# A change to a kernel

A Trainium2 kernel in Tile for eight cores. Each change is traced through the code before it is run; then its result is given, and at the end why.

## The inputs

From the reference program:

~~~python
kernel_name = 'mk_xattn_ffn_d1_seqx_r2_a79cbe'
~~~

The reference program's inputs, by name, type and shape, before any split over the cores:

~~~text
x: bfloat16 [16, 224, 512]
ctx_768: bfloat16 [16, 750, 384]
L0_xattn_Wq: bfloat16 [512, 512]
L0_xattn_bq: bfloat16 [512]
L0_xattn_Wk: bfloat16 [512, 384]
L0_xattn_bk: bfloat16 [512]
L0_xattn_Wv: bfloat16 [512, 384]
L0_xattn_bv: bfloat16 [512]
L0_xattn_Wo: bfloat16 [512, 512]
L0_xattn_bo: bfloat16 [512]
L0_ffn_w1: bfloat16 [8, 512, 256]
L0_ffn_b1: bfloat16 [8, 256]
L0_ffn_w2: bfloat16 [8, 256, 512]
L0_ffn_b2: bfloat16 [8, 512]
L0_ffn_centroids: bfloat16 [8, 512]
L0_ffn_w_route: bfloat16 [8, 512]
~~~

## The kernel

This version passes the check below.

~~~python
from concourse import mybir
from concourse.masks import make_identity
F32 = mybir.dt.float32
BF = mybir.dt.bfloat16
AF = mybir.ActivationFunctionType
ALU = mybir.AluOpType
CORES = 8
NB = 2
T = 224
TP = 112
D = 512
C = 384
KV = 750
JT = 125
NJ = 6
H = 16
E = 8
SCALE = 1.0 / (32.0 ** 0.5)
EPS = 1e-5
def input_shard_spec():
    s = ("core_a", "core_b", "hbm")
    return {"x": (s, None, None), "ctx_768": (s, None, None)}
def kernel(tc, ins, outs):
    nc = tc.nc
    ins = {k: v[tuple(slice(None) for _ in v.shape)] for k, v in ins.items()}
    out = outs[0][:, :, :]
    x, ctx = ins["x"], ins["ctx_768"]
    Wq, Wk, Wv, Wo = (ins["L0_xattn_W" + c] for c in "qkvo")
    bq, bk, bv, bo = (ins["L0_xattn_b" + c] for c in "qkvo")
    w1, b1, w2, b2 = (ins["L0_ffn_" + c] for c in ("w1", "b1", "w2", "b2"))
    cent, wroute = ins["L0_ffn_centroids"], ins["L0_ffn_w_route"]
    from contextlib import ExitStack
    with ExitStack() as es:
        cp = es.enter_context(tc.sbuf_pool(name="const", bufs=1))
        wk2 = es.enter_context(tc.sbuf_pool(name="work", bufs=2))
        pp = es.enter_context(tc.sbuf_pool(name="probs", bufs=6))
        ps_s = es.enter_context(tc.psum_pool(name="ps_s", bufs=2))
        ps_o = es.enter_context(tc.psum_pool(name="ps_o", bufs=1))
        ps_g = es.enter_context(tc.psum_pool(name="ps_g", bufs=3))
        def gen(shape, dt=F32):
            return ps_g.tile(shape, dt, name="gen", tag="gen")
        xt = [cp.tile([TP, 2, D], BF, name=f"x{b}") for b in range(NB)]
        small = cp.tile([28, 128], BF, name="small")
        rt = cp.tile([2 * E, D], BF, name="rt")
        bo_b = cp.tile([TP, D], BF, name="bo_b")
        b2p = cp.tile([128, D], BF, name="b2p")
        w1s = cp.tile([128, 4, E, 256], BF, name="w1s")
        w2s = cp.tile([128, 16, D], BF, name="w2s")
        WqT = cp.tile([128, 4, D], BF, name="WqT")
        WkT = cp.tile([128, 3, D], BF, name="WkT")
        WvT = cp.tile([128, 3, D], BF, name="WvT")
        WoT = cp.tile([128, 4, D], BF, name="WoT")
        ctxT = [cp.tile([128, 3, 752], BF, name=f"ctxT{b}") for b in range(NB)]
        for b in range(NB):
            nc.scalar.dma_start(out=xt[b][:], in_=x[b].rearrange("(t p) d -> p t d", p=TP))
        nc.gpsimd.dma_start(out=small[0:4, :], in_=bq.rearrange("(m p) -> m p", p=128))
        nc.gpsimd.dma_start(out=small[4:8, :], in_=bk.rearrange("(m p) -> m p", p=128))
        nc.gpsimd.dma_start(out=small[8:12, :], in_=bv.rearrange("(m p) -> m p", p=128))
        nc.gpsimd.dma_start(out=small[12:28, :], in_=b1.rearrange("e (h p) -> (e h) p", p=128))
        nc.gpsimd.dma_start(out=rt[0:E, :], in_=cent)
        nc.gpsimd.dma_start(out=rt[E:2 * E, :], in_=wroute)
        nc.gpsimd.dma_start(out=bo_b[:], in_=bo.rearrange("(o d) -> o d", o=1).to_broadcast([TP, D]))
        ctx_f = ctx.rearrange("b s c -> (b s) c")
        off = [0, 2]
        nc.sync.dma_start_transpose(out=WkT[:], in_=Wk)
        nc.sync.dma_start_transpose(out=ctxT[0][:], in_=ctx_f[0:752, :])
        nc.sync.dma_start_transpose(out=WqT[:], in_=Wq)
        nc.sync.dma_start_transpose(out=WvT[:], in_=Wv)
        nc.sync.dma_start_transpose(out=ctxT[1][:], in_=ctx_f[748:1500, :])
        nc.sync.dma_start_transpose(out=WoT[:], in_=Wo)
        ident = cp.tile([128, 128], BF, name="ident")
        make_identity(nc, ident[:])
        nc.gpsimd.memset(b2p[:], 0.0)
        nc.gpsimd.dma_start(out=b2p[0:E, :], in_=b2)
        for e in range(E):
            nc.gpsimd.dma_start(out=w1s[:, :, e, :], in_=w1[e].rearrange("(k p) h -> p k h", p=128))
        nc.gpsimd.dma_start(out=w2s[:], in_=w2.rearrange("e (h p) d -> p (e h) d", p=128))
        Vaug = [cp.tile([JT, NJ, H, 33], BF, name=f"V{b}") for b in range(NB)]
        for b in range(NB):
            nc.gpsimd.memset(Vaug[b][:, :, :, 32:33], 1.0)
        cols = cp.tile([128, 28], F32, name="cols")
        pt = gen([128, 28], BF)
        nc.tensor.transpose(pt[:], small[:], ident[:28, :28])
        nc.vector.tensor_copy(cols[:], pt[:])
        mhalf = cp.tile([128, 1], F32, name="mhalf")
        nc.gpsimd.memset(mhalf[:], -0.5)
        def rsqrt(ap, n):
            nc.gpsimd.tensor_tensor(ap, ap, mhalf[:n, :], ALU.pow)
        csq = cp.tile([E, D], F32, name="csq")
        cn = cp.tile([E, 1], F32, name="cn")
        nc.vector.tensor_tensor(csq[:], rt[0:E, :], rt[0:E, :], ALU.mult)
        nc.vector.reduce_sum(cn[:], csq[:], axis=mybir.AxisListType.X)
        nc.vector.tensor_scalar(cn[:], cn[:], 1e-24, None, ALU.max)
        rsqrt(cn[:], E)
        nc.vector.tensor_scalar(rt[0:E, :], rt[0:E, :], cn[:], None, ALU.mult)
        wr = cp.tile([128, 4, 16], BF, name="wr")
        pr = gen([128, 4, 16], BF)
        for k in range(4):
            nc.tensor.transpose(pr[:, k, :], rt[:, k * 128:(k + 1) * 128], ident[:16, :16])
        nc.vector.tensor_copy(wr[:], pr[:])
        def layernorm(src, dst, tag):
            st = wk2.tile([TP, 6], F32, name="st", tag="st" + tag)
            mv = wk2.tile([TP, 2], F32, name="mv", tag="mv" + tag)
            rs = wk2.tile([TP, 1], F32, name="rs", tag="rs" + tag)
            nc.vector.bn_stats(st[:], src)
            nc.vector.bn_aggr(mv[:], st[:])
            nc.vector.tensor_scalar(rs[:], mv[:, 1:2], EPS, None, ALU.add)
            rsqrt(rs[:], TP)
            nc.vector.tensor_scalar(dst, src, mv[:, 0:1], rs[:], ALU.subtract, ALU.mult)
            return mv, rs
        xb = [cp.tile([TP, 2, D], F32, name=f"xb{b}") for b in range(NB)]
        xnT = [cp.tile([128, 4, T], BF, name=f"xnT{b}") for b in range(NB)]
        QT = [cp.tile([128, 4, T], BF, name=f"QT{b}") for b in range(NB)]
        KT = [cp.tile([128, 4, KV], BF, name=f"KT{b}") for b in range(NB)]
        def transposes(src, dstT, t, n=4):
            p = gen([128, n, TP], BF)
            for k in range(n):
                nc.tensor.transpose(p[:, k, :], src[:, k * 128:(k + 1) * 128], ident[:TP, :TP])
            return p
        def ln1(b):
            for t in range(2):
                xn = wk2.tile([TP, D], BF, name="xn", tag="xn")
                layernorm(xt[b][:, t, :], xn[:], "1")
                p = transposes(xn, xnT[b], t)
                nc.vector.tensor_copy(xnT[b][:, :, t * TP:(t + 1) * TP], p[:])
                nc.gpsimd.tensor_tensor(xb[b][:, t, :], xt[b][:, t, :], bo_b[:], ALU.add)
        def qproj(b):
            for m2 in range(2):
                p = gen([128, 2, T])
                for i in range(2):
                    m = m2 * 2 + i
                    for k in range(4):
                        nc.tensor.matmul(p[:, i, :], lhsT=WqT[:, k, m * 128:(m + 1) * 128],
                                         rhs=xnT[b][:, k, :], start=(k == 0), stop=(k == 3))
                nc.vector.tensor_tensor(
                    QT[b][:, m2 * 2:m2 * 2 + 2, :], p[:],
                    cols[:, m2 * 2:m2 * 2 + 2].unsqueeze(2).to_broadcast([128, 2, T]), ALU.add)
        def kproj(b, g):
            for h in range(2):
                p = gen([128, 375])
                for k in range(3):
                    nc.tensor.matmul(p[:], lhsT=WkT[:, k, g * 128:(g + 1) * 128],
                                     rhs=ctxT[b][:, k, off[b] + h * 375:off[b] + (h + 1) * 375],
                                     start=(k == 0), stop=(k == 2))
                nc.vector.tensor_scalar(KT[b][:, g, h * 375:(h + 1) * 375], p[:],
                                        cols[:, 4 + g:5 + g], None, ALU.add)
        def vproj(b, j):
            p = gen([JT, D])
            for k in range(3):
                nc.tensor.matmul(p[:], lhsT=ctxT[b][:, k, off[b] + j * JT:off[b] + (j + 1) * JT],
                                 rhs=WvT[:, k, :], start=(k == 0), stop=(k == 2))
            nc.vector.tensor_copy(Vaug[b][:, j, :, 0:32], p[:].rearrange("p (h d) -> p h d", d=32))
        attn = [cp.tile([128, 2, D], BF, name=f"attn{b}") for b in range(NB)]
        def attention(b, g):
            o = ps_o.tile([128, 2, 4, 33], F32, name="o", tag="o")
            first = True
            for r in range(3):
                pts = []
                for half in range(2):
                    s = ps_s.tile([JT, 2, 512], F32, name="s", tag="s")
                    pts.append(s)
                for jj in range(2):
                    j = r * 2 + jj
                    for hh in range(4):
                        nc.tensor.matmul(pts[hh // 2][:, hh % 2, jj * T:(jj + 1) * T],
                                         lhsT=KT[b][32 * hh:32 * hh + 32, g, j * JT:(j + 1) * JT],
                                         rhs=QT[b][32 * hh:32 * hh + 32, g, :],
                                         start=True, stop=True)
                pbs = []
                for half in range(2):
                    pb = pp.tile([JT, 2, 2, T], BF, name="pb", tag="pb")
                    nc.scalar.activation(
                        pb[:], pts[half][:, :, 0:2 * T].rearrange("p h (j t) -> p h j t", t=T),
                        AF.Exp, scale=SCALE)
                    pbs.append(pb)
                for half in range(2):
                    for h2 in range(2):
                        hh = half * 2 + h2
                        for jj in range(2):
                            j = r * 2 + jj
                            for qt in range(2):
                                nc.tensor.matmul(o[:, qt, hh, :],
                                                 lhsT=pbs[half][:, h2, jj, qt * 96:qt * 96 + 128],
                                                 rhs=Vaug[b][:, j, g * 4 + hh, :],
                                                 start=first, stop=(j == NJ - 1), skip_group_check=True)
                                first = False
            rc = wk2.tile([128, 2, 4], F32, name="rc", tag="rc")
            nc.vector.reciprocal(rc[:], o[:, :, :, 32])
            nc.vector.tensor_tensor(
                attn[b][:, :, g * 128:(g + 1) * 128].rearrange("p q (h d) -> p q h d", d=32),
                o[:, :, :, 0:32], rc[:].unsqueeze(3).to_broadcast([128, 2, 4, 32]), ALU.mult)
        attnT = [cp.tile([128, 4, T], BF, name=f"attnT{b}") for b in range(NB)]
        x1 = [cp.tile([TP, 2, D], F32, name=f"x1{b}") for b in range(NB)]
        x1nT = [cp.tile([128, 4, T], BF, name=f"x1nT{b}") for b in range(NB)]
        gp = [cp.tile([TP, 2, 128], BF, name=f"gp{b}") for b in range(NB)]
        gB = [cp.tile([128, E, T], BF, name=f"gB{b}") for b in range(NB)]
        gT = [cp.tile([128, T], BF, name=f"gT{b}") for b in range(NB)]
        pre = [cp.tile([128, 16, T], BF, name=f"pre{b}") for b in range(NB)]
        hid = pre
        mine = cp.tile([TP, 4, D], BF, name="mine")
        every = cp.tile([TP, CORES, 4, D], BF, name="every")
        for b in range(NB):
            nc.gpsimd.memset(gp[b][:], 0.0)
        def post_attn(b):
            for g in range(4):
                p = gen([128, 2, 128], BF)
                for qt in range(2):
                    nc.tensor.transpose(p[:, qt, :], attn[b][:, qt, g * 128:(g + 1) * 128], ident[:])
                nc.vector.tensor_scalar(attnT[b][:, g, 0:128], p[:, 0, :], cols[:, 8 + g:9 + g], None, ALU.add)
                nc.vector.tensor_scalar(attnT[b][:, g, 128:T], p[:, 1, 32:128], cols[:, 8 + g:9 + g], None, ALU.add)
            for t in range(2):
                p = gen([TP, D])
                for g in range(4):
                    nc.tensor.matmul(p[:], lhsT=attnT[b][:, g, t * TP:(t + 1) * TP], rhs=WoT[:, g, :],
                                     start=(g == 0), stop=(g == 3))
                nc.vector.tensor_tensor(x1[b][:, t, :], p[:], xb[b][:, t, :], ALU.add)
                xn = wk2.tile([TP, D], BF, name="x1n", tag="x1n")
                mv, rs = layernorm(x1[b][:, t, :], xn[:], "2")
                p = transposes(xn, x1nT[b], t)
                nc.vector.tensor_copy(x1nT[b][:, :, t * TP:(t + 1) * TP], p[:])
                pl = gen([TP, 16])
                for k in range(4):
                    nc.tensor.matmul(pl[:], lhsT=x1nT[b][:, k, t * TP:(t + 1) * TP], rhs=wr[:, k, :],
                                     start=(k == 0), stop=(k == 3))
                lg = wk2.tile([TP, 16], F32, name="lg", tag="lg")
                nc.vector.tensor_copy(lg[:], pl[:])
                inv = wk2.tile([TP, 1], F32, name="inv", tag="inv")
                nc.vector.tensor_tensor(inv[:], rs[:], rs[:], ALU.mult)
                nc.vector.tensor_scalar(inv[:], inv[:], mv[:, 1:2], float(D), ALU.mult, ALU.mult)
                nc.vector.tensor_scalar(inv[:], inv[:], 1e-24, None, ALU.max)
                rsqrt(inv[:], TP)
                l8 = wk2.tile([TP, E], F32, name="l8", tag="l8")
                nc.vector.scalar_tensor_tensor(l8[:], lg[:, 0:E], inv[:], lg[:, E:16], ALU.mult, ALU.add)
                m8 = wk2.tile([TP, E], F32, name="m8", tag="m8")
                nc.vector.max(m8[:], l8[:])
                lm = wk2.tile([TP, E], F32, name="lm", tag="lm")
                nc.vector.tensor_scalar(lm[:], l8[:], m8[:, 0:1], None, ALU.subtract)
                ex = wk2.tile([TP, E], F32, name="ex", tag="ex")
                nc.scalar.activation(ex[:], lm[:], AF.Exp)
                gm = wk2.tile([TP, E], F32, name="gm", tag="gm")
                sm = wk2.tile([TP, 1], F32, name="sm", tag="sm")
                nc.vector.scalar_tensor_tensor(gm[:], l8[:], m8[:, 1:2], ex[:], ALU.is_ge, ALU.mult, accum_out=sm[:])
                nc.vector.reciprocal(sm[:], sm[:])
                nc.vector.tensor_scalar(gp[b][:, t, 0:E], gm[:], sm[:], None, ALU.mult)
                p = gen([128, TP], BF)
                nc.tensor.transpose(p[:], gp[b][:, t, :], ident[:TP, :TP])
                nc.vector.tensor_copy(gT[b][:, t * TP:(t + 1) * TP], p[:])
                for e4 in range(2):
                    p = gen([128, 4, TP])
                    for e in range(4):
                        nc.tensor.matmul(p[:, e, :], lhsT=gp[b][:, t, e4 * 4 + e:e4 * 4 + e + 1].to_broadcast([TP, 128]),
                                         rhs=ident[:TP, :TP], start=True, stop=True)
                    nc.vector.tensor_copy(gB[b][:, e4 * 4:e4 * 4 + 4, t * TP:(t + 1) * TP], p[:])
        def ffn1(b):
            for e in range(E):
                p = gen([128, 2, T])
                for h in range(2):
                    for k in range(4):
                        nc.tensor.matmul(p[:, h, :], lhsT=w1s[:, k, e, h * 128:(h + 1) * 128], rhs=x1nT[b][:, k, :],
                                         start=(k == 0), stop=(k == 3))
                nc.vector.tensor_tensor(
                    pre[b][:, 2 * e:2 * e + 2, :], p[:],
                    cols[:, 12 + 2 * e:14 + 2 * e].unsqueeze(2).to_broadcast([128, 2, T]), ALU.add)
        def gelu(b, n=2):
            for q in range(16 // n):
                nc.scalar.activation(hid[b][:, q * n:(q + 1) * n, :], pre[b][:, q * n:(q + 1) * n, :], AF.Gelu)
            for e in range(E):
                nc.vector.tensor_tensor(hid[b][:, 2 * e:2 * e + 2, :], hid[b][:, 2 * e:2 * e + 2, :],
                                        gB[b][:, e:e + 1, :].to_broadcast([128, 2, T]), ALU.mult)
        def ffn2(b):
            for t in range(2):
                p = gen([TP, D])
                nc.tensor.matmul(p[:], lhsT=gT[b][:, t * TP:(t + 1) * TP], rhs=b2p[:], start=True, stop=False)
                for k in range(16):
                    nc.tensor.matmul(p[:], lhsT=hid[b][:, k, t * TP:(t + 1) * TP], rhs=w2s[:, k, :],
                                     start=False, stop=(k == 15))
                nc.vector.tensor_tensor(mine[:, b * 2 + t, :], p[:], x1[b][:, t, :], ALU.add)
        ln1(0)
        qproj(0)
        kproj(0, 0)
        for j in range(NJ):
            vproj(0, j)
        for g in range(4):
            attention(0, g)
            if g < 3:
                kproj(0, g + 1)
        ln1(1)
        qproj(1)
        kproj(1, 0)
        for j in range(NJ):
            vproj(1, j)
        for g in range(4):
            attention(1, g)
            if g < 3:
                kproj(1, g + 1)
        post_attn(0)
        ffn1(0)
        post_attn(1)
        gelu(0)
        ffn2(0)
        ffn1(1)
        gelu(1)
        ffn2(1)
        with tc.collective(replica_groups=[list(range(8))], shared_outs=[every[:]], sems=1) as cc:
            (recv,) = cc.sems
            cc.remote_dma_broadcast_einops(every[:], mine[:], remote_sem=recv, repeat="R p q d -> S p R q d")
            cc.wait_inc(recv, 16, acquire=[every[:]])
        nc.sync.dma_start(out=out.rearrange("(r b) (t p) d -> p r (b t) d", b=2, p=TP), in_=every[:])
~~~

## The check

Each version is built for the chip and then run in the instruction-level simulator with its race detector on. The run must end, and the outputs must be finite and agree with the reference within bounds. A version can fail by a data race, a semaphore race, a deadlock, NaN or inf, wrong values, a read of memory that it has not written, or a refusal by the build. The simulator fills memory that was never written with NaN and refuses most reads of bytes that still belong to an earlier tile. Tile gives a tile its slot at its first write; tiles of one tag take their slots in the order in which the code first writes them, while other ready work may be reordered; a deadlock over slots is found when the kernel is built.

## Change 1, to the kernel above

~~~diff
--- before.py
+++ after.py
@@ -1,4 +1,6 @@
+import math
 from concourse import mybir
+from concourse.libnrt import PhysicalAddress, get_dma_mask_from_physical, logical_to_physical_core_id
 from concourse.masks import make_identity
 F32 = mybir.dt.float32
 BF = mybir.dt.bfloat16
@@ -33,7 +35,7 @@
     with ExitStack() as es:
         cp = es.enter_context(tc.sbuf_pool(name="const", bufs=1))
         wk2 = es.enter_context(tc.sbuf_pool(name="work", bufs=2))
-        pp = es.enter_context(tc.sbuf_pool(name="probs", bufs=6))
+        pp = es.enter_context(tc.sbuf_pool(name="probs", bufs=4))
         ps_s = es.enter_context(tc.psum_pool(name="ps_s", bufs=2))
         ps_o = es.enter_context(tc.psum_pool(name="ps_o", bufs=1))
         ps_g = es.enter_context(tc.psum_pool(name="ps_g", bufs=3))
@@ -51,53 +53,70 @@
         WvT = cp.tile([128, 3, D], BF, name="WvT")
         WoT = cp.tile([128, 4, D], BF, name="WoT")
         ctxT = [cp.tile([128, 3, 752], BF, name=f"ctxT{b}") for b in range(NB)]
-        for b in range(NB):
-            nc.scalar.dma_start(out=xt[b][:], in_=x[b].rearrange("(t p) d -> p t d", p=TP))
-        nc.gpsimd.dma_start(out=small[0:4, :], in_=bq.rearrange("(m p) -> m p", p=128))
-        nc.gpsimd.dma_start(out=small[4:8, :], in_=bk.rearrange("(m p) -> m p", p=128))
-        nc.gpsimd.dma_start(out=small[8:12, :], in_=bv.rearrange("(m p) -> m p", p=128))
-        nc.gpsimd.dma_start(out=small[12:28, :], in_=b1.rearrange("e (h p) -> (e h) p", p=128))
-        nc.gpsimd.dma_start(out=rt[0:E, :], in_=cent)
-        nc.gpsimd.dma_start(out=rt[E:2 * E, :], in_=wroute)
-        nc.gpsimd.dma_start(out=bo_b[:], in_=bo.rearrange("(o d) -> o d", o=1).to_broadcast([TP, D]))
         ctx_f = ctx.rearrange("b s c -> (b s) c")
         off = [0, 2]
+        nc.scalar.dma_start(out=xt[0][:], in_=x[0].rearrange("(t p) d -> p t d", p=TP))
         nc.sync.dma_start_transpose(out=WkT[:], in_=Wk)
         nc.sync.dma_start_transpose(out=ctxT[0][:], in_=ctx_f[0:752, :])
         nc.sync.dma_start_transpose(out=WqT[:], in_=Wq)
         nc.sync.dma_start_transpose(out=WvT[:], in_=Wv)
+        nc.scalar.dma_start(out=small[0:4, :], in_=bq.rearrange("(m p) -> m p", p=128))
+        nc.scalar.dma_start(out=small[4:8, :], in_=bk.rearrange("(m p) -> m p", p=128))
+        nc.scalar.dma_start(out=small[8:12, :], in_=bv.rearrange("(m p) -> m p", p=128))
+        nc.scalar.dma_start(out=small[12:28, :], in_=b1.rearrange("e (h p) -> (e h) p", p=128))
         nc.sync.dma_start_transpose(out=ctxT[1][:], in_=ctx_f[748:1500, :])
         nc.sync.dma_start_transpose(out=WoT[:], in_=Wo)
         ident = cp.tile([128, 128], BF, name="ident")
         make_identity(nc, ident[:])
-        nc.gpsimd.memset(b2p[:], 0.0)
-        nc.gpsimd.dma_start(out=b2p[0:E, :], in_=b2)
-        for e in range(E):
-            nc.gpsimd.dma_start(out=w1s[:, :, e, :], in_=w1[e].rearrange("(k p) h -> p k h", p=128))
-        nc.gpsimd.dma_start(out=w2s[:], in_=w2.rearrange("e (h p) d -> p (e h) d", p=128))
+        mhalf = cp.tile([128, 1], F32, name="mhalf")
+        nc.gpsimd.memset(mhalf[:], -0.5)
+        econst = cp.tile([128, E], F32, name="econst")
+        nc.gpsimd.memset(econst[:], math.e)
         Vaug = [cp.tile([JT, NJ, H, 33], BF, name=f"V{b}") for b in range(NB)]
         for b in range(NB):
             nc.gpsimd.memset(Vaug[b][:, :, :, 32:33], 1.0)
+        attnT = [cp.tile([128, 4, T], BF, name=f"attnT{b}") for b in range(NB)]
+        x1 = [cp.tile([TP, 2, D], F32, name=f"x1{b}") for b in range(NB)]
+        x1nT = [cp.tile([128, 4, T], BF, name=f"x1nT{b}") for b in range(NB)]
+        gp = [cp.tile([TP, 2, 128], BF, name=f"gp{b}") for b in range(NB)]
+        gB = [cp.tile([128, E, T], BF, name=f"gB{b}") for b in range(NB)]
+        gT = [cp.tile([128, T], BF, name=f"gT{b}") for b in range(NB)]
+        pre = [cp.tile([128, 16, T], BF, name=f"pre{b}") for b in range(NB)]
+        for b in range(NB):
+            nc.gpsimd.memset(gp[b][:], 0.0)
+        nc.gpsimd.memset(b2p[:], 0.0)
+        def late_loads():
+            nc.sync.dma_start(out=xt[1][:], in_=x[1].rearrange("(t p) d -> p t d", p=TP))
+            nc.sync.dma_start(out=bo_b[:], in_=bo.rearrange("(o d) -> o d", o=1).to_broadcast([TP, D]))
+            nc.sync.dma_start(out=rt[0:E, :], in_=cent)
+            nc.sync.dma_start(out=rt[E:2 * E, :], in_=wroute)
+            nc.sync.dma_start(out=b2p[0:E, :], in_=b2)
+            for e in range(E):
+                nc.sync.dma_start(out=w1s[:, :, e, :], in_=w1[e].rearrange("(k p) h -> p k h", p=128))
+            for i in range(4):
+                nc.sync.dma_start(out=w2s[:, 4 * i:4 * i + 4, :],
+                                  in_=w2[2 * i:2 * i + 2].rearrange("e (h p) d -> p (e h) d", p=128))
         cols = cp.tile([128, 28], F32, name="cols")
-        pt = gen([128, 28], BF)
-        nc.tensor.transpose(pt[:], small[:], ident[:28, :28])
-        nc.vector.tensor_copy(cols[:], pt[:])
-        mhalf = cp.tile([128, 1], F32, name="mhalf")
-        nc.gpsimd.memset(mhalf[:], -0.5)
+        wr = cp.tile([128, 4, 16], BF, name="wr")
         def rsqrt(ap, n):
             nc.gpsimd.tensor_tensor(ap, ap, mhalf[:n, :], ALU.pow)
-        csq = cp.tile([E, D], F32, name="csq")
-        cn = cp.tile([E, 1], F32, name="cn")
-        nc.vector.tensor_tensor(csq[:], rt[0:E, :], rt[0:E, :], ALU.mult)
-        nc.vector.reduce_sum(cn[:], csq[:], axis=mybir.AxisListType.X)
-        nc.vector.tensor_scalar(cn[:], cn[:], 1e-24, None, ALU.max)
-        rsqrt(cn[:], E)
-        nc.vector.tensor_scalar(rt[0:E, :], rt[0:E, :], cn[:], None, ALU.mult)
-        wr = cp.tile([128, 4, 16], BF, name="wr")
-        pr = gen([128, 4, 16], BF)
-        for k in range(4):
-            nc.tensor.transpose(pr[:, k, :], rt[:, k * 128:(k + 1) * 128], ident[:16, :16])
-        nc.vector.tensor_copy(wr[:], pr[:])
+        def bias_cols():
+            pt = gen([128, 28], BF)
+            nc.tensor.transpose(pt[:], small[:], ident[:28, :28])
+            nc.vector.tensor_copy(cols[:], pt[:])
+        def route_weights():
+            csq = cp.tile([E, D], F32, name="csq")
+            cn = cp.tile([E, 1], F32, name="cn")
+            nc.gpsimd.tensor_tensor(csq[:], rt[0:E, :], rt[0:E, :], ALU.mult)
+            nc.vector.reduce_sum(cn[:], csq[:], axis=mybir.AxisListType.X)
+            nc.vector.tensor_scalar(cn[:], cn[:], 1e-24, None, ALU.max)
+            rsqrt(cn[:], E)
+            nc.vector.tensor_scalar(rt[0:E, :], rt[0:E, :], cn[:], None, ALU.mult)
+        def route_weights_T():
+            pr = gen([128, 4, 16], BF)
+            for k in range(4):
+                nc.tensor.transpose(pr[:, k, :], rt[:, k * 128:(k + 1) * 128], ident[:16, :16])
+            nc.vector.tensor_copy(wr[:], pr[:])
         def layernorm(src, dst, tag):
             st = wk2.tile([TP, 6], F32, name="st", tag="st" + tag)
             mv = wk2.tile([TP, 2], F32, name="mv", tag="mv" + tag)
@@ -112,38 +131,37 @@
         xnT = [cp.tile([128, 4, T], BF, name=f"xnT{b}") for b in range(NB)]
         QT = [cp.tile([128, 4, T], BF, name=f"QT{b}") for b in range(NB)]
         KT = [cp.tile([128, 4, KV], BF, name=f"KT{b}") for b in range(NB)]
-        def transposes(src, dstT, t, n=4):
+        def transposes(src, n=4):
             p = gen([128, n, TP], BF)
             for k in range(n):
                 nc.tensor.transpose(p[:, k, :], src[:, k * 128:(k + 1) * 128], ident[:TP, :TP])
             return p
-        def ln1(b):
+        xn1 = [cp.tile([TP, 2, D], BF, name=f"xn1{b}") for b in range(NB)]
+        def ln1_stats(b):
             for t in range(2):
-                xn = wk2.tile([TP, D], BF, name="xn", tag="xn")
-                layernorm(xt[b][:, t, :], xn[:], "1")
-                p = transposes(xn, xnT[b], t)
-                nc.vector.tensor_copy(xnT[b][:, :, t * TP:(t + 1) * TP], p[:])
+                layernorm(xt[b][:, t, :], xn1[b][:, t, :], "1")
                 nc.gpsimd.tensor_tensor(xb[b][:, t, :], xt[b][:, t, :], bo_b[:], ALU.add)
-        def qproj(b):
-            for m2 in range(2):
-                p = gen([128, 2, T])
-                for i in range(2):
-                    m = m2 * 2 + i
-                    for k in range(4):
-                        nc.tensor.matmul(p[:, i, :], lhsT=WqT[:, k, m * 128:(m + 1) * 128],
-                                         rhs=xnT[b][:, k, :], start=(k == 0), stop=(k == 3))
-                nc.vector.tensor_tensor(
-                    QT[b][:, m2 * 2:m2 * 2 + 2, :], p[:],
-                    cols[:, m2 * 2:m2 * 2 + 2].unsqueeze(2).to_broadcast([128, 2, T]), ALU.add)
-        def kproj(b, g):
-            for h in range(2):
-                p = gen([128, 375])
-                for k in range(3):
-                    nc.tensor.matmul(p[:], lhsT=WkT[:, k, g * 128:(g + 1) * 128],
-                                     rhs=ctxT[b][:, k, off[b] + h * 375:off[b] + (h + 1) * 375],
-                                     start=(k == 0), stop=(k == 2))
-                nc.vector.tensor_scalar(KT[b][:, g, h * 375:(h + 1) * 375], p[:],
-                                        cols[:, 4 + g:5 + g], None, ALU.add)
+        def ln1_T(b, t):
+            p = transposes(xn1[b][:, t, :])
+            nc.vector.tensor_copy(xnT[b][:, :, t * TP:(t + 1) * TP], p[:])
+        def qproj(b, m2):
+            p = gen([128, 2, T])
+            for i in range(2):
+                m = m2 * 2 + i
+                for k in range(4):
+                    nc.tensor.matmul(p[:, i, :], lhsT=WqT[:, k, m * 128:(m + 1) * 128],
+                                     rhs=xnT[b][:, k, :], start=(k == 0), stop=(k == 3))
+            nc.vector.tensor_tensor(
+                QT[b][:, m2 * 2:m2 * 2 + 2, :], p[:],
+                cols[:, m2 * 2:m2 * 2 + 2].unsqueeze(2).to_broadcast([128, 2, T]), ALU.add)
+        def kproj(b, g, h):
+            p = gen([128, 375])
+            for k in range(3):
+                nc.tensor.matmul(p[:], lhsT=WkT[:, k, g * 128:(g + 1) * 128],
+                                 rhs=ctxT[b][:, k, off[b] + h * 375:off[b] + (h + 1) * 375],
+                                 start=(k == 0), stop=(k == 2))
+            nc.vector.tensor_scalar(KT[b][:, g, h * 375:(h + 1) * 375], p[:],
+                                    cols[:, 4 + g:5 + g], None, ALU.add)
         def vproj(b, j):
             p = gen([JT, D])
             for k in range(3):
@@ -151,158 +169,234 @@
                                  rhs=WvT[:, k, :], start=(k == 0), stop=(k == 2))
             nc.vector.tensor_copy(Vaug[b][:, j, :, 0:32], p[:].rearrange("p (h d) -> p h d", d=32))
         attn = [cp.tile([128, 2, D], BF, name=f"attn{b}") for b in range(NB)]
-        def attention(b, g):
-            o = ps_o.tile([128, 2, 4, 33], F32, name="o", tag="o")
-            first = True
-            for r in range(3):
-                pts = []
-                for half in range(2):
-                    s = ps_s.tile([JT, 2, 512], F32, name="s", tag="s")
-                    pts.append(s)
-                for jj in range(2):
-                    j = r * 2 + jj
-                    for hh in range(4):
-                        nc.tensor.matmul(pts[hh // 2][:, hh % 2, jj * T:(jj + 1) * T],
-                                         lhsT=KT[b][32 * hh:32 * hh + 32, g, j * JT:(j + 1) * JT],
-                                         rhs=QT[b][32 * hh:32 * hh + 32, g, :],
-                                         start=True, stop=True)
-                pbs = []
-                for half in range(2):
-                    pb = pp.tile([JT, 2, 2, T], BF, name="pb", tag="pb")
-                    nc.scalar.activation(
-                        pb[:], pts[half][:, :, 0:2 * T].rearrange("p h (j t) -> p h j t", t=T),
-                        AF.Exp, scale=SCALE)
-                    pbs.append(pb)
-                for half in range(2):
-                    for h2 in range(2):
-                        hh = half * 2 + h2
-                        for jj in range(2):
-                            j = r * 2 + jj
-                            for qt in range(2):
-                                nc.tensor.matmul(o[:, qt, hh, :],
-                                                 lhsT=pbs[half][:, h2, jj, qt * 96:qt * 96 + 128],
-                                                 rhs=Vaug[b][:, j, g * 4 + hh, :],
-                                                 start=first, stop=(j == NJ - 1), skip_group_check=True)
-                                first = False
-            rc = wk2.tile([128, 2, 4], F32, name="rc", tag="rc")
-            nc.vector.reciprocal(rc[:], o[:, :, :, 32])
+        def scores(b, g, r):
+            pts = [ps_s.tile([JT, 2, 512], F32, name="s", tag="s") for _ in range(2)]
+            for jj in range(2):
+                j = r * 2 + jj
+                for hh in range(4):
+                    nc.tensor.matmul(pts[hh // 2][:, hh % 2, jj * T:(jj + 1) * T],
+                                     lhsT=KT[b][32 * hh:32 * hh + 32, g, j * JT:(j + 1) * JT],
+                                     rhs=QT[b][32 * hh:32 * hh + 32, g, :],
+                                     start=True, stop=True)
+            pbs = []
+            for half in range(2):
+                pb = pp.tile([JT, 2, 2, T], BF, name="pb", tag="pb")
+                nc.scalar.activation(
+                    pb[:], pts[half][:, :, 0:2 * T].rearrange("p h (j t) -> p h j t", t=T),
+                    AF.Exp, scale=SCALE)
+                pbs.append(pb)
+            return pbs
+        opool = {}
+        def av(b, g, r, pbs):
+            if r == 0:
+                opool["o"] = ps_o.tile([128, 2, 4, 33], F32, name="o", tag="o")
+            o = opool["o"]
+            first = r == 0
+            for half in range(2):
+                for h2 in range(2):
+                    hh = half * 2 + h2
+                    for jj in range(2):
+                        j = r * 2 + jj
+                        for qt in range(2):
+                            nc.tensor.matmul(o[:, qt, hh, :],
+                                             lhsT=pbs[half][:, h2, jj, qt * 96:qt * 96 + 128],
+                                             rhs=Vaug[b][:, j, g * 4 + hh, :],
+                                             start=first, stop=(j == NJ - 1), skip_group_check=True)
+                            first = False
+            if r == 2:
+                rc = wk2.tile([128, 2, 4], F32, name="rc", tag="rc")
+                nc.vector.reciprocal(rc[:], o[:, :, :, 32])
+                nc.vector.tensor_tensor(
+                    attn[b][:, :, g * 128:(g + 1) * 128].rearrange("p q (h d) -> p q h d", d=32),
+                    o[:, :, :, 0:32], rc[:].unsqueeze(3).to_broadcast([128, 2, 4, 32]), ALU.mult)
+        def attn_T(b, g):
+            p = gen([128, 2, 128], BF)
+            for qt in range(2):
+                nc.tensor.transpose(p[:, qt, :], attn[b][:, qt, g * 128:(g + 1) * 128], ident[:])
+            nc.vector.tensor_scalar(attnT[b][:, g, 0:128], p[:, 0, :], cols[:, 8 + g:9 + g], None, ALU.add)
+            nc.vector.tensor_scalar(attnT[b][:, g, 128:T], p[:, 1, 32:128], cols[:, 8 + g:9 + g], None, ALU.add)
+        ln2 = {}
+        def wo(b, t):
+            p = gen([TP, D])
+            for g in range(4):
+                nc.tensor.matmul(p[:], lhsT=attnT[b][:, g, t * TP:(t + 1) * TP], rhs=WoT[:, g, :],
+                                 start=(g == 0), stop=(g == 3))
+            nc.vector.tensor_tensor(x1[b][:, t, :], p[:], xb[b][:, t, :], ALU.add)
+            xn = wk2.tile([TP, D], BF, name="x1n", tag="x1n")
+            ln2[b, t] = (xn, *layernorm(x1[b][:, t, :], xn[:], "2"))
+        def x1n_T(b, t):
+            p = transposes(ln2[b, t][0])
+            nc.vector.tensor_copy(x1nT[b][:, :, t * TP:(t + 1) * TP], p[:])
+        def logits(b, t):
+            _, mv, rs = ln2[b, t]
+            pl = gen([TP, 16])
+            for k in range(4):
+                nc.tensor.matmul(pl[:], lhsT=x1nT[b][:, k, t * TP:(t + 1) * TP], rhs=wr[:, k, :],
+                                 start=(k == 0), stop=(k == 3))
+            lg = wk2.tile([TP, 16], F32, name="lg", tag="lg")
+            nc.vector.tensor_copy(lg[:], pl[:])
+            inv = wk2.tile([TP, 1], F32, name="inv", tag="inv")
+            nc.vector.tensor_tensor(inv[:], rs[:], rs[:], ALU.mult)
+            nc.vector.tensor_scalar(inv[:], inv[:], mv[:, 1:2], float(D), ALU.mult, ALU.mult)
+            nc.vector.tensor_scalar(inv[:], inv[:], 1e-24, None, ALU.max)
+            rsqrt(inv[:], TP)
+            l8 = wk2.tile([TP, E], F32, name="l8", tag="l8")
+            nc.vector.scalar_tensor_tensor(l8[:], lg[:, 0:E], inv[:], lg[:, E:16], ALU.mult, ALU.add)
+            m8 = wk2.tile([TP, E], F32, name="m8", tag="m8")
+            nc.vector.max(m8[:], l8[:])
+            lm = wk2.tile([TP, E], F32, name="lm", tag="lm")
+            nc.vector.tensor_scalar(lm[:], l8[:], m8[:, 0:1], None, ALU.subtract)
+            ex = wk2.tile([TP, E], F32, name="ex", tag="ex")
+            nc.gpsimd.tensor_tensor(ex[:], econst[:TP, :], lm[:], ALU.pow)
+            gm = wk2.tile([TP, E], F32, name="gm", tag="gm")
+            sm = wk2.tile([TP, 1], F32, name="sm", tag="sm")
+            nc.vector.scalar_tensor_tensor(gm[:], l8[:], m8[:, 1:2], ex[:], ALU.is_ge, ALU.mult, accum_out=sm[:])
+            nc.vector.reciprocal(sm[:], sm[:])
+            nc.vector.tensor_scalar(gp[b][:, t, 0:E], gm[:], sm[:], None, ALU.mult)
+        def gates_T(b, t):
+            p = gen([128, TP], BF)
+            nc.tensor.transpose(p[:], gp[b][:, t, :], ident[:TP, :TP])
+            nc.vector.tensor_copy(gT[b][:, t * TP:(t + 1) * TP], p[:])
+        def gates_B(b, t):
+            for e4 in range(2):
+                p = gen([128, 4, TP])
+                for e in range(4):
+                    c = e4 * 4 + e
+                    nc.tensor.matmul(p[:, e, :], lhsT=gp[b][:, t, c:c + 1].to_broadcast([TP, 128]),
+                                     rhs=ident[:TP, :TP], start=True, stop=True)
+                nc.vector.tensor_copy(gB[b][:, e4 * 4:e4 * 4 + 4, t * TP:(t + 1) * TP], p[:])
+        def w1mm(b, e):
+            p = gen([128, 2, T])
+            for h in range(2):
+                for k in range(4):
+                    nc.tensor.matmul(p[:, h, :], lhsT=w1s[:, k, e, h * 128:(h + 1) * 128], rhs=x1nT[b][:, k, :],
+                                     start=(k == 0), stop=(k == 3))
+            return p
+        def gate_mul(b, e):
+            nc.vector.tensor_tensor(pre[b][:, 2 * e:2 * e + 2, :], pre[b][:, 2 * e:2 * e + 2, :],
+                                    gB[b][:, e:e + 1, :].to_broadcast([128, 2, T]), ALU.mult)
+        def ffn1_early(b, e):
+            p = w1mm(b, e)
             nc.vector.tensor_tensor(
-                attn[b][:, :, g * 128:(g + 1) * 128].rearrange("p q (h d) -> p q h d", d=32),
-                o[:, :, :, 0:32], rc[:].unsqueeze(3).to_broadcast([128, 2, 4, 32]), ALU.mult)
-        attnT = [cp.tile([128, 4, T], BF, name=f"attnT{b}") for b in range(NB)]
-        x1 = [cp.tile([TP, 2, D], F32, name=f"x1{b}") for b in range(NB)]
-        x1nT = [cp.tile([128, 4, T], BF, name=f"x1nT{b}") for b in range(NB)]
-        gp = [cp.tile([TP, 2, 128], BF, name=f"gp{b}") for b in range(NB)]
-        gB = [cp.tile([128, E, T], BF, name=f"gB{b}") for b in range(NB)]
-        gT = [cp.tile([128, T], BF, name=f"gT{b}") for b in range(NB)]
-        pre = [cp.tile([128, 16, T], BF, name=f"pre{b}") for b in range(NB)]
-        hid = pre
-        mine = cp.tile([TP, 4, D], BF, name="mine")
-        every = cp.tile([TP, CORES, 4, D], BF, name="every")
-        for b in range(NB):
-            nc.gpsimd.memset(gp[b][:], 0.0)
-        def post_attn(b):
-            for g in range(4):
-                p = gen([128, 2, 128], BF)
-                for qt in range(2):
-                    nc.tensor.transpose(p[:, qt, :], attn[b][:, qt, g * 128:(g + 1) * 128], ident[:])
-                nc.vector.tensor_scalar(attnT[b][:, g, 0:128], p[:, 0, :], cols[:, 8 + g:9 + g], None, ALU.add)
-                nc.vector.tensor_scalar(attnT[b][:, g, 128:T], p[:, 1, 32:128], cols[:, 8 + g:9 + g], None, ALU.add)
-            for t in range(2):
-                p = gen([TP, D])
-                for g in range(4):
-                    nc.tensor.matmul(p[:], lhsT=attnT[b][:, g, t * TP:(t + 1) * TP], rhs=WoT[:, g, :],
-                                     start=(g == 0), stop=(g == 3))
-                nc.vector.tensor_tensor(x1[b][:, t, :], p[:], xb[b][:, t, :], ALU.add)
-                xn = wk2.tile([TP, D], BF, name="x1n", tag="x1n")
-                mv, rs = layernorm(x1[b][:, t, :], xn[:], "2")
-                p = transposes(xn, x1nT[b], t)
-                nc.vector.tensor_copy(x1nT[b][:, :, t * TP:(t + 1) * TP], p[:])
-                pl = gen([TP, 16])
-                for k in range(4):
-                    nc.tensor.matmul(pl[:], lhsT=x1nT[b][:, k, t * TP:(t + 1) * TP], rhs=wr[:, k, :],
-                                     start=(k == 0), stop=(k == 3))
-                lg = wk2.tile([TP, 16], F32, name="lg", tag="lg")
-                nc.vector.tensor_copy(lg[:], pl[:])
-                inv = wk2.tile([TP, 1], F32, name="inv", tag="inv")
-                nc.vector.tensor_tensor(inv[:], rs[:], rs[:], ALU.mult)
-                nc.vector.tensor_scalar(inv[:], inv[:], mv[:, 1:2], float(D), ALU.mult, ALU.mult)
-                nc.vector.tensor_scalar(inv[:], inv[:], 1e-24, None, ALU.max)
-                rsqrt(inv[:], TP)
-                l8 = wk2.tile([TP, E], F32, name="l8", tag="l8")
-                nc.vector.scalar_tensor_tensor(l8[:], lg[:, 0:E], inv[:], lg[:, E:16], ALU.mult, ALU.add)
-                m8 = wk2.tile([TP, E], F32, name="m8", tag="m8")
-                nc.vector.max(m8[:], l8[:])
-                lm = wk2.tile([TP, E], F32, name="lm", tag="lm")
-                nc.vector.tensor_scalar(lm[:], l8[:], m8[:, 0:1], None, ALU.subtract)
-                ex = wk2.tile([TP, E], F32, name="ex", tag="ex")
-                nc.scalar.activation(ex[:], lm[:], AF.Exp)
-                gm = wk2.tile([TP, E], F32, name="gm", tag="gm")
-                sm = wk2.tile([TP, 1], F32, name="sm", tag="sm")
-                nc.vector.scalar_tensor_tensor(gm[:], l8[:], m8[:, 1:2], ex[:], ALU.is_ge, ALU.mult, accum_out=sm[:])
-                nc.vector.reciprocal(sm[:], sm[:])
-                nc.vector.tensor_scalar(gp[b][:, t, 0:E], gm[:], sm[:], None, ALU.mult)
-                p = gen([128, TP], BF)
-                nc.tensor.transpose(p[:], gp[b][:, t, :], ident[:TP, :TP])
-                nc.vector.tensor_copy(gT[b][:, t * TP:(t + 1) * TP], p[:])
-                for e4 in range(2):
-                    p = gen([128, 4, TP])
-                    for e in range(4):
-                        nc.tensor.matmul(p[:, e, :], lhsT=gp[b][:, t, e4 * 4 + e:e4 * 4 + e + 1].to_broadcast([TP, 128]),
-                                         rhs=ident[:TP, :TP], start=True, stop=True)
-                    nc.vector.tensor_copy(gB[b][:, e4 * 4:e4 * 4 + 4, t * TP:(t + 1) * TP], p[:])
-        def ffn1(b):
-            for e in range(E):
-                p = gen([128, 2, T])
-                for h in range(2):
-                    for k in range(4):
-                        nc.tensor.matmul(p[:, h, :], lhsT=w1s[:, k, e, h * 128:(h + 1) * 128], rhs=x1nT[b][:, k, :],
-                                         start=(k == 0), stop=(k == 3))
-                nc.vector.tensor_tensor(
-                    pre[b][:, 2 * e:2 * e + 2, :], p[:],
-                    cols[:, 12 + 2 * e:14 + 2 * e].unsqueeze(2).to_broadcast([128, 2, T]), ALU.add)
-        def gelu(b, n=2):
+                pre[b][:, 2 * e:2 * e + 2, :], p[:],
+                cols[:, 12 + 2 * e:14 + 2 * e].unsqueeze(2).to_broadcast([128, 2, T]), ALU.add)
+        def gelu_early(b, n):
             for q in range(16 // n):
-                nc.scalar.activation(hid[b][:, q * n:(q + 1) * n, :], pre[b][:, q * n:(q + 1) * n, :], AF.Gelu)
-            for e in range(E):
-                nc.vector.tensor_tensor(hid[b][:, 2 * e:2 * e + 2, :], hid[b][:, 2 * e:2 * e + 2, :],
-                                        gB[b][:, e:e + 1, :].to_broadcast([128, 2, T]), ALU.mult)
-        def ffn2(b):
-            for t in range(2):
-                p = gen([TP, D])
-                nc.tensor.matmul(p[:], lhsT=gT[b][:, t * TP:(t + 1) * TP], rhs=b2p[:], start=True, stop=False)
-                for k in range(16):
-                    nc.tensor.matmul(p[:], lhsT=hid[b][:, k, t * TP:(t + 1) * TP], rhs=w2s[:, k, :],
-                                     start=False, stop=(k == 15))
-                nc.vector.tensor_tensor(mine[:, b * 2 + t, :], p[:], x1[b][:, t, :], ALU.add)
-        ln1(0)
-        qproj(0)
-        kproj(0, 0)
-        for j in range(NJ):
-            vproj(0, j)
-        for g in range(4):
-            attention(0, g)
-            if g < 3:
-                kproj(0, g + 1)
-        ln1(1)
-        qproj(1)
-        kproj(1, 0)
-        for j in range(NJ):
-            vproj(1, j)
-        for g in range(4):
-            attention(1, g)
-            if g < 3:
-                kproj(1, g + 1)
-        post_attn(0)
-        ffn1(0)
-        post_attn(1)
-        gelu(0)
-        ffn2(0)
-        ffn1(1)
-        gelu(1)
-        ffn2(1)
-        with tc.collective(replica_groups=[list(range(8))], shared_outs=[every[:]], sems=1) as cc:
-            (recv,) = cc.sems
-            cc.remote_dma_broadcast_einops(every[:], mine[:], remote_sem=recv, repeat="R p q d -> S p R q d")
-            cc.wait_inc(recv, 16, acquire=[every[:]])
-        nc.sync.dma_start(out=out.rearrange("(r b) (t p) d -> p r (b t) d", b=2, p=TP), in_=every[:])
+                sl = slice(q * n, (q + 1) * n)
+                nc.scalar.activation(pre[b][:, sl, :], pre[b][:, sl, :], AF.Gelu)
+                for e in range(q * n // 2, (q + 1) * n // 2):
+                    gate_mul(b, e)
+        def ffn1(b, e):
+            p = w1mm(b, e)
+            for h in range(2):
+                kt = 2 * e + h
+                nc.scalar.activation(pre[b][:, kt, :], p[:, h, :], AF.Gelu, bias=cols[:, 12 + kt:13 + kt])
+        def ffn2(b, t, dst, c0=0, c1=D):
+            p = gen([TP, c1 - c0])
+            for k in range(16):
+                nc.tensor.matmul(p[:], lhsT=pre[b][:, k, t * TP:(t + 1) * TP], rhs=w2s[:, k, c0:c1],
+                                 start=(k == 0), stop=False)
+            nc.tensor.matmul(p[:], lhsT=gT[b][:, t * TP:(t + 1) * TP], rhs=b2p[:, c0:c1], start=False, stop=True)
+            nc.vector.tensor_tensor(dst, p[:], x1[b][:, t, c0:c1], ALU.add)
+        HC = D // 2
+        y = [cp.tile([TP, 2, D], BF, name="y0"), cp.tile([TP, D], BF, name="y1"),
+             cp.tile([TP, HC], BF, name="y2"), cp.tile([TP, HC], BF, name="y3")]
+        rv = [cp.tile([TP, CORES, 2, D], BF, name="rv0"), cp.tile([TP, CORES, D], BF, name="rv1"),
+              cp.tile([TP, CORES, HC], BF, name="rv2"), cp.tile([TP, CORES, HC], BF, name="rv3")]
+        ET = mybir.EngineType
+        with tc.manual_schedule(engines={ET.PE, ET.Activation, ET.SP}):
+            late_loads()
+            bias_cols()
+            ln1_stats(0)
+            kproj(0, 0, 0)
+            kproj(0, 0, 1)
+            kproj(0, 1, 0)
+            ln1_T(0, 0)
+            ln1_T(0, 1)
+            kproj(0, 1, 1)
+            qproj(0, 0)
+            pend = scores(0, 0, 0)
+            route_weights()
+            ln1_stats(1)
+            fill = []
+            fill.append([lambda: vproj(0, 0), lambda: vproj(0, 1)])
+            fill.append([lambda: vproj(0, 2), lambda: vproj(0, 3)])
+            fill.append([lambda: vproj(0, 4), lambda: vproj(0, 5)])
+            fill.append([lambda: qproj(0, 1), lambda: kproj(0, 2, 0)])
+            fill.append([lambda: kproj(0, 2, 1), lambda: ln1_T(1, 0)])
+            fill.append([lambda: kproj(0, 3, 0), lambda: kproj(0, 3, 1)])
+            fill.append([lambda: ln1_T(1, 1), lambda: qproj(1, 0)])
+            fill.append([lambda: qproj(1, 1), lambda: kproj(1, 0, 0)])
+            fill.append([lambda: kproj(1, 0, 1), lambda: vproj(1, 0)])
+            fill.append([lambda: vproj(1, 1), lambda: vproj(1, 2)])
+            fill.append([lambda: route_weights_T(), lambda: vproj(1, 3), lambda: attn_T(0, 0)])
+            fill.append([lambda: vproj(1, 4), lambda: vproj(1, 5), lambda: attn_T(0, 1)])
+            fill.append([lambda: kproj(1, 1, 0), lambda: kproj(1, 1, 1), lambda: attn_T(0, 2)])
+            fill.append([lambda: attn_T(0, 3), lambda: wo(0, 0), lambda: wo(0, 1)])
+            fill.append([lambda: kproj(1, 2, 0), lambda: kproj(1, 2, 1)])
+            fill.append([lambda: x1n_T(0, 0), lambda: x1n_T(0, 1), lambda: kproj(1, 3, 0)])
+            fill.append([lambda: logits(0, 0), lambda: logits(0, 1), lambda: ffn1_early(0, 0)])
+            fill.append([lambda: kproj(1, 3, 1), lambda: ffn1_early(0, 1)])
+            fill.append([lambda: gates_B(0, 0), lambda: gates_T(0, 0), lambda: ffn1_early(0, 2)])
+            fill.append([lambda: gates_B(0, 1), lambda: gates_T(0, 1), lambda: ffn1_early(0, 3)])
+            fill.append([lambda: ffn1_early(0, 4)])
+            fill.append([lambda: ffn1_early(0, 5)])
+            fill.append([lambda: ffn1_early(0, 6)])
+            fill.append([lambda: ffn1_early(0, 7)])
+            rounds = [(b, g, r) for b in range(NB) for g in range(4) for r in range(3)]
+            for i, rd in enumerate(rounds):
+                for f in fill[i]:
+                    f()
+                nxt = scores(*rounds[i + 1]) if i + 1 < len(rounds) else None
+                av(*rd, pend)
+                pend = nxt
+                if i == 20:
+                    attn_T(1, 0)
+                    attn_T(1, 1)
+            gelu_early(0, 4)
+            attn_T(1, 2)
+            attn_T(1, 3)
+            wo(1, 0)
+            wo(1, 1)
+            ffn2(0, 0, y[0][:, 0, :])
+            x1n_T(1, 0)
+            x1n_T(1, 1)
+            ffn2(0, 1, y[0][:, 1, :])
+            logits(1, 0)
+            logits(1, 1)
+            ffn1(1, 0)
+            ffn1(1, 1)
+            gates_B(1, 0)
+            gates_B(1, 1)
+            gates_T(1, 0)
+            gates_T(1, 1)
+            gate_mul(1, 0)
+            gate_mul(1, 1)
+            for e in range(2, E):
+                ffn1(1, e)
+                gate_mul(1, e)
+            ffn2(1, 0, y[1][:])
+            ffn2(1, 1, y[2][:], 0, HC)
+            ffn2(1, 1, y[3][:], HC, D)
+        ov = out.rearrange("(r b) (t p) d -> b t p r d", b=2, p=TP)
+        with tc.collective(replica_groups=[list(range(8))], shared_outs=[t[:] for t in rv], sems=4) as cc:
+            for arm in tc.SwitchCoreId([ET.Pool, ET.SP], n=128):
+                me = arm.logical
+                rank = me % CORES
+                base = me - rank
+                def phys(r):
+                    return logical_to_physical_core_id(base + r, arm.node_id_4)
+                dst = PhysicalAddress.from_phys(phys(0), node_id=arm.node_id_4)
+                mask = get_dma_mask_from_physical(phys(rank), phys(0))
+                for i in range(4):
+                    cc.remote_dma(rv[i][:, rank], y[i][:], remote_sem=cc.sems[i],
+                                  pid=dst.pnc, routing_id=dst.rid, dma_engine_mask=mask)
+                if rank == 0:
+                    n = sum(bin(get_dma_mask_from_physical(phys(r), phys(0))).count("1") for r in range(CORES))
+                    for i in range(4):
+                        cc.wait_inc(cc.sems[i], n, acquire=[rv[i][:]])
+                    for t in range(2):
+                        nc.sync.dma_start(out=ov[0, t], in_=rv[0][:, :, t, :])
+                    nc.sync.dma_start(out=ov[1, 0], in_=rv[1][:])
+                    nc.sync.dma_start(out=ov[1, 1][:, :, 0:HC], in_=rv[2][:])
+                    nc.sync.dma_start(out=ov[1, 1][:, :, HC:D], in_=rv[3][:])
~~~

### Trace

1. The diff, in order.
- Imports: `math`, `PhysicalAddress`, `get_dma_mask_from_physical`, `logical_to_physical_core_id`.
- Pool `probs`: 6 to 4 slots.
- Loads: `small` moves to the ACT queue. `xt[1]`, `bo_b`, `rt`, `b2p`, `w1s`, `w2s` move to SP in `late_loads`. The transposing loads stay on SP.
- New `econst`. `csq` is computed on Pool. `ex` becomes `pow` on Pool.
- `xn1` replaces tag `xn`. Projections, attention, gates and the FFN are split into pieces.
- `ffn1` applies Gelu straight from PSUM. `ffn2` adds `b2p` last and takes column halves.
- `mine`/`every` become `y[0..3]`/`rv[0..3]`.
- `tc.manual_schedule` covers PE, Activation, SP. A table `fill` has 24 entries.
- The broadcast becomes four `cc.remote_dma` per core to rank 0, with four semaphores. Only rank 0 writes `out`.

2. Loads. SP and ACT issue HWDGE DMAs, and the Trainium skill's DMA page ties a cast during DMA to GpSimd. Do the moved loads cast? The destinations are BF. `x` already went to BF `xt` through `nc.scalar`, and the attention weights went through 2-byte transposes, so those arrive as 2-byte data. The input list gives the biases, `cent`, `w1` and `w2` as bfloat16. The name `setup_float32` does not decide it, since `x` is 2-byte under the same name. A mixed set would be refused. This set is not mixed.

3. Load contents. `w2[2*i:2*i+2]` has 2 experts × 2 halves = 4 rows of k, stored in `w2s[:, 4*i:4*i+4]`. For i = 3 that is 12..15, so all 16 are written. `b2p` is zeroed on Pool before `late_loads` writes rows 0..7, and Tile orders the overlap. `late_loads()` is the first call in the block, so `bo_b`, `rt` and `xt[1]` have a writer before any traced read.

4. Space. Fixed growth is `xn1` 4096 B and `econst` 32 B. Removed are tag `xn`, 2 × 1024 B, and two `pb` slots, 2 × 1792 B. `y` is 2048 + 1024 + 512 + 512 = 4096 B, equal to `mine`. `rv` is 16384 + 8192 + 4096 + 4096 = 32768 B, equal to `every`. The net is 4128 - 5632, a decrease. PSUM stays 2×2 + 1 + 3 = 8 banks.

5. Slots of `pb` and `s`, under fixed PE and ACT order. Start: `scores(0,0,0)` takes pb 0,1. At i = 0, `scores` of round 1 takes pb 2,3, then `av` of round 0 reads 0,1. At i = 1, scores of round 2 need the two `s` tiles, freed by the exps of round 1, and its exps need pb 0,1, freed by `av` of round 0, already earlier on PE. At i = 22, round 23's exps need round 21's pair, read by `av` at i = 21. At i = 23 no scores are issued. No cycle: four slots are enough.

6. Is each K and Q group ready for scores issued one round early? A writer that comes later in the code than these scores would leave them reading unwritten bytes.
- Round 0: `kproj(0,0,0/1)`, `qproj(0,0)` before it.
- Round 3, issued at i = 2: both halves of `kproj(0,1)` ran in the prologue.
- Round 6, at i = 5: `qproj(0,1)`, `kproj(0,2,0)` in fill 3, second half in fill 4.
- Round 9, at i = 8: fill 5.
- Round 12, at i = 11: `qproj(1,0)` fill 6, `kproj(1,0)` fills 7 and 8.
- Round 15, at i = 14: fill 12.
- Round 18, at i = 17: `kproj(1,2)` fill 14, `qproj(1,1)` fill 7.
- Round 21, at i = 20: `kproj(1,3,0)` fill 15, the other half fill 17.
All closed.

7. V: `av` at i = 0,1,2 needs j = 0..5 in pairs, from fills 0,1,2. For b = 1, `av` at i = 12 follows fills 8 to 11, which hold `vproj(1,0)` through `vproj(1,5)`. `ln1_T(1,0)` is in fill 4 and `ln1_T(1,1)` in fill 6 just ahead of `qproj(1,0)`.

8. Later fills. `attn_T(0,0..2)` in fills 10..12 follow `av` of rounds 2, 5, 8; `attn_T(0,3)` in fill 13 follows round 11. `wo(0,t)` comes after it. `x1n_T` is fill 15, `logits` fill 16 with `wr` from fill 10, gates fills 18 and 19. `attn_T(1,0/1)` after i = 20 follow rounds 14 and 17; `attn_T(1,2/3)` come after round 23. `gelu_early(0,4)` covers e = 0,1 up to 6,7, after all eight `ffn1_early`.

9. Could the kept `ln2` tiles be recycled too early? Tags `x1n`, `mv2`, `rs2` have 2 slots: (0,0), (0,1), then (1,0), (1,1). `logits(0,*)` in fill 16 is traced before `wo(1,0)`, so its reads come before the reuse.

10. Tag `gen`, 3 slots: every function ends with the consumer of its tile. The only ACT consumer is `ffn1(1,e)`. ACT reaches it after `gelu_early`, which waits only for DVE work on earlier PE output. PE waiting at `ffn2(0,0)` for `gate_mul` waits on ACT and DVE work whose inputs came earlier. No cycle. `o` in `ps_o` is one slot; the next group's first `av` waits for the DVE reads of the old one.

11. PSUM flags. `av` sets `first` only at r = 0 on its first matmul; later rounds use `start=False`, so the bank's bits stay set and sums add, as the Trainium skill's PSUM page describes. Does a `gen` matmul between rounds clear them? It lies in another bank. In `ffn2`, `start=(k == 0)`, then 15 more, then the `b2p` term adds; the sum is unchanged.

12. Arithmetic and operands. `ex` is e to the power `lm`, with positive base and `lm` ≤ 0, so finite. Pool reads only SBUF there: `econst`, `lm`, `rt`. ACT may read `p` in PSUM, with bias `cols[:, 12 + kt:13 + kt]`, kt up to 15 giving column 27. `gate_mul(1,0/1)` follow `gates_B(1,*)`. `gp` columns 8..127 stay zero, so `gT` rows 8..127 are zero.

13. The transfer. `rv[0][:, rank]` is [112,2,512], like `y[0]`; `rv[1]` gives [112,512]; the others [112,256]. Each i has its own semaphore, so no increment of one transfer satisfies another's wait. n sums the bit counts of the masks `(phys(r), phys(0))`, the same arguments the senders use with rank = r. The passing code waits for 16 from 8 senders; two engines per sender would give 16 here also. The exact increment per `remote_dma` lies in the library, but the count follows the mask consistently. `rv` is in `shared_outs`, and `acquire=[rv[i][:]]` orders rank 0's reads.

14. Output layout. `ov[0, t]` is [p, r, d], matching `rv[0][:, :, t, :]`; `ov[1,0]` and the two halves of `ov[1,1]` complete the tensor on rank 0. Ranks 1 to 7 write nothing, where every core wrote before. Is their `out` examined? The printed code has no output specification and does not say. If all cores' copies are compared, unwritten memory shows as NaN. This is the largest open point.

15. Weighing. The schedule, slots, banks, space, shapes and semaphores all close. One condition outside the printed lines remains: whether only rank 0's output counts. The riskiest new access is rank 0's read of `rv`, closed by `cc.wait_inc(cc.sems[i], n, acquire=[rv[i][:]])`. The forecast is a pass; failing that, NaN in the outputs of the other ranks.

Verdict before the run: it passes the check (chance of passing: 74 in 100).

### Result

The version passed the check.

## Why change 1 passed

A near version read memory that it had not written, or went out of bounds:

~~~text
concourse.bass_interp.WorkerFailure: Worker process crashed during simulation: 1 (exit code 1), 2 (exit code 1), 3 (exit code 1), 4 (exit code 1), 5 (exit code 1), 6 (exit code 1), 7 (exit code 1), 8 (exit code 1)
Worker 1 raised RuntimeError: Attempt to read data for sbuf tensor V0_146 (id: 23) accessed memory that's partially uninitialized
(The other workers' errors are in this exception's `raised`, and on stderr.)
~~~

From that version to this one:

~~~diff
--- before.py
+++ after.py
@@ -292,5 +292,4 @@
                 kt = 2 * e + h
                 nc.scalar.activation(pre[b][:, kt, :], p[:, h, :], AF.Gelu, bias=cols[:, 12 + kt:13 + kt])
-            gate_mul(b, e)
         def ffn2(b, t, dst, c0=0, c1=D):
             p = gen([TP, c1 - c0])
@@ -322,7 +321,7 @@
             fill = []
             fill.append([lambda: vproj(0, 0), lambda: vproj(0, 1)])
-            fill.append([lambda: qproj(0, 1), lambda: vproj(0, 2)])
-            fill.append([lambda: vproj(0, 3), lambda: vproj(0, 4)])
-            fill.append([lambda: vproj(0, 5), lambda: kproj(0, 2, 0)])
+            fill.append([lambda: vproj(0, 2), lambda: vproj(0, 3)])
+            fill.append([lambda: vproj(0, 4), lambda: vproj(0, 5)])
+            fill.append([lambda: qproj(0, 1), lambda: kproj(0, 2, 0)])
             fill.append([lambda: kproj(0, 2, 1), lambda: ln1_T(1, 0)])
             fill.append([lambda: kproj(0, 3, 0), lambda: kproj(0, 3, 1)])
@@ -372,6 +371,9 @@
             gates_T(1, 0)
             gates_T(1, 1)
+            gate_mul(1, 0)
+            gate_mul(1, 1)
             for e in range(2, E):
                 ffn1(1, e)
+                gate_mul(1, e)
             ffn2(1, 0, y[1][:])
             ffn2(1, 1, y[2][:], 0, HC)
~~~

The reported fault lies in the order of the table `fill`. `for f in fill[i]: f()` runs before `av(*rd, pend)`, and `av` for round r reads `Vaug[b][:, j, g * 4 + hh, :]` with j = 2r and 2r + 1. PE order is held by `tc.manual_schedule`. A read traced before its writer has no write to wait for.

This version writes the V blocks in matching pairs: 0,1 then 2,3 then 4,5, ending with `vproj(0, 4)` and `vproj(0, 5)`. So each `av` finds both blocks written.

The near version put `qproj(0, 1)` beside `vproj(0, 2)` in the second entry. `av` at i = 1 then read j = 3, whose columns 0:32 nothing had written, while column 32 held the memset's 1.0. Its third entry stopped at j = 4, so i = 2 would have met j = 5 unwritten as well. The message names tensor `V0_146` as "partially uninitialized", which fits. It gives no instruction, but in the code's order i = 1 is the first `av` that reads an unwritten block of V0. Moving `qproj(0, 1)` to the fourth entry is safe, since its first reader is round 6's scores, issued at i = 5.

The diff also removes a second fault, which the message does not report. In the near version `ffn1` ended with `gate_mul(b, e)`, so `ffn1(1, 0)` and `ffn1(1, 1)` read `gB[1]` before `gates_B(1, 0)` and `gates_B(1, 1)` wrote it. Here `gate_mul(1, 0)` and `gate_mul(1, 1)` follow the gates.

The deciding rule, that unwritten memory may as a rule not be read, comes from the message; the order comes from the code.

On a chip. No chip run of this version is shown, and a pass in the simulator leaves that open.

The trace in hindsight. Step 7 decided it: "from fills 0,1,2" closes exactly the read that failed in the near version, though step 15 ranked the `rv` read as riskiest. Step 10 is false where it says "every function ends with the consumer of its tile": `transposes` and `w1mm` end with `return p`, and `logits` ends by writing `gp`. The true fact is that each `gen` tile is read in its caller or the same function before the next `gen` tile is made, so its conclusion stands. The other counts hold: 4128 - 5632, eight banks, four `pb` slots. Steps 13 and 14 rested on unprinted matter. The pass settles that the build accepted the moved loads, that the announced counts were met, and that rank 0's write alone satisfies the check.

To carry over. When projection work is interleaved by hand between attention rounds, list for each round which blocks its matmuls read and confirm that each block's writer comes earlier in the code, round by round.
